# AdaLN block: mLSTM token mixer followed by a routed mixture of experts

A Trainium2 kernel in raw Bass, and a series of changes to it. Each change is traced through the code, then its result is given.

The kernel processes B batch rows in a software pipeline: each compute engine's `body(b, ...)` runs the expert steps of row b while finishing the mLSTM and gating of row b + 1 and starting row b + 2. The tensor engine makes the expert products in PSUM banks, the vector engine applies bias, ReLU and gate into `hg`, and the scalar and gpsimd engines split operands into high and low parts and do the activations and norms. Gate values are copied to `gate_rows`, stored to `gates_d`, and broadcast over the partitions into one of two `gate_bc` buffers in four expert groups, `CHUNKS`. All ordering between engines is by explicit semaphores such as `s_grow`, `s_gst`, `s_gbc` and `s_hg`, whose thresholds grow with the row and step number. A preamble transposes the weights and computes the modulation columns `mods`.

## The inputs

The reference program's inputs, by name, type and shape:

~~~text
L0_attn_x: float32 [8, 512, 128]
L0_attn_norm_w: float32 [128]
L0_attn_Wq: float32 [64, 128]
L0_attn_Wk: float32 [64, 128]
L0_attn_Wv: float32 [64, 128]
L0_attn_wi_w: float32 [1, 128]
L0_attn_wi_b: float32 [1]
L0_attn_wf_w: float32 [1, 128]
L0_attn_wf_b: float32 [1]
L0_attn_Wo: float32 [64, 128]
L0_attn_bo: float32 [64]
L0_attn_Wout: float32 [128, 64]
L0_ffn_Wr: float32 [128, 8]
L0_ffn_br: float32 [8]
L0_ffn_W1: float32 [8, 128, 256]
L0_ffn_b1: float32 [8, 256]
L0_ffn_W2: float32 [8, 256, 128]
L0_ffn_b2: float32 [8, 128]
L0_c: float32 [8, 128]
L0_wmod: float32 [128, 768]
~~~

## The kernel

This version passes the check below. Parts that the changes do not touch are left out, as marked.

~~~python
import concourse.bass as bass
from concourse import mybir
from contextlib import ExitStack
def adaln_mlstm_moe_kernel(
    nc: bass.Bass,
    x_in: bass.AP,
    norm_w: bass.AP,
    Wq: bass.AP,
    Wk: bass.AP,
    Wv: bass.AP,
    wi_w: bass.AP,
    wi_b: bass.AP,
    wf_w: bass.AP,
    wf_b: bass.AP,
    Wo: bass.AP,
    bo: bass.AP,
    Wout: bass.AP,
    Wr: bass.AP,
    br: bass.AP,
    W1: bass.AP,
    b1: bass.AP,
    W2: bass.AP,
# ... lines 23 to 26 left out
):
# ... lines 28 to 30 left out
    ALU = mybir.AluOpType
    ACT = mybir.ActivationFunctionType
    P = 128
    B, T, D = x_in.shape
    DH = Wq.shape[0]
    E = Wr.shape[1]
    FF = W1.shape[2]
    NT = T // P
    NU = FF // P
    N = E * NU
    LAG = 3
    NMOD = wmod.shape[1] // D
    LN_EPS, RMS_EPS = 1e-5, 1e-6
    SCALE = float(DH) ** -0.5
    FAR = 1e30
    NZ = DH + 2
    NVO = NZ + DH
    NS = DH + 1
    LO, LO2 = 32, 64
    GK = P
    R_C, R_B1, R_WI, R_WF, R_NORM, R_END = 0, B, B + E * NU, B + E * NU + 1, B + E * NU + 2, B + E * NU + 3
    WIDTH = [T - P * j for j in range(NT)]
    START = [sum(WIDTH[:j]) for j in range(NT)]
    NW = sum(WIDTH)
    CONSTS = 8 + E
    POOL_STEPS = (1, 8, 9, 10, 11, 12, 13, 14, 15)
    BEFORE_LAST_STEPS = (1, 8, 12, 13, 15)
    LAST_STEPS = (1, 4, 6, 8, 10, 12)
    WIDE_FILL = {8: 1, 9: 1, 10: 1, 11: 1, 12: 1, 13: 2}
    CHUNKS = ((0, 1), (1, 2), (2, 4), (4, E))
    ctx = ExitStack()
    with ctx:
        def sb(name, shape, dt=fp32):
            return ctx.enter_context(nc.sbuf_tensor(name, shape, dt))
        def sem(name):
            return ctx.enter_context(nc.semaphore(name))
        ident = sb("ident", [P, P])
        ones = sb("ones", [P, P])
        tri = sb("tri", [P, P])
        far = sb("far", [P, P])
        mean_col = sb("mean_col", [P, 1])
        neg_row = sb("neg_row", [1, T])
        iota_e = sb("iota_e", [P, E])
        minus_half = sb("minus_half", [P, NT])
        mask_e = sb("mask_e", [P, N, E])
        small_rows = sb("small_rows", [R_END, D])
        qk_raw = sb("qk_raw", [2 * DH, D])
        vo_raw = sb("vo_raw", [2 * DH, D])
        wout_raw = sb("wout_raw", [D, DH])
        wmod_sb = sb("wmod_sb", [D, NMOD * D])
        w1_raw = sb("w1_raw", [D, E, FF])
        w2_raw = sb("w2_raw", [P, E, NU, D])
        b2_raw = sb("b2_raw", [GK, D])
        wr_sb = sb("wr_sb", [D, E])
# ... lines 85 to 99 left out
        w1_lo = sb("w1_lo", [D, E, FF], fp32r)
        w2_hi = sb("w2_hi", [P, E, NU, D], fp32r)
        w2_lo = sb("w2_lo", [P, E, NU, D], fp32r)
        neg_b1 = sb("neg_b1", [P, N])
        b1_sel = sb("b1_sel", [P, N, LO2 + E])
        b2_parts3 = sb("b2_parts3", [GK, D], fp32r)
        x_all = sb("x_all", [P, B * T])
        h2_hi = sb("h2_hi", [D, 2 * T], fp32r)
        h2_lo = sb("h2_lo", [D, 2 * T], fp32r)
        gate_rows = sb("gate_rows", [LO2 + E, T])
        gateT = sb("gateT", [GK, 2 * T], fp32r)
        gate_bc = [sb(f"gate_bc{k}", [P, E, T]) for k in range(2)]
        gates_d = nc.dram_tensor("gates_d", [B, E * T], fp32).ap()
        stats = [sb(f"stats{k}", [P, NT, 6]) for k in range(2)]
        mv = [sb(f"mv{k}", [P, NT, 2]) for k in range(2)]
        var_eps = [sb(f"var_eps{k}", [P, NT]) for k in range(2)]
        rstd = [sb(f"rstd{k}", [P, NT]) for k in range(2)]
        xn = [sb(f"xn{k}", [P, NT, D]) for k in range(2)]
        hT = sb("hT", [D, T])
        h_ga = sb("h_ga", [D, T])
        sq = sb("sq", [D, T])
        ms_eps = sb("ms_eps", [P, NT])
        rms = sb("rms", [P, NT])
        rms2 = sb("rms2", [P, NT])
        rms_inv = sb("rms_inv", [P, NT])
# ... lines 125 to 156 left out
        bank = [ctx.enter_context(nc.psum_tensor(f"bank{k}", [P, 512], fp32)) for k in range(8)]
        up_bank, b2_bank = bank[0:4], bank[4]
        bA, bB, bC = bank[5], bank[6], bank[7]
        s_small = sem("s_small")
        s_wqko = sem("s_wqko")
# ... lines 162 to 173 left out
        s_wT = sem("s_wT")
        s_cols = sem("s_cols")
        s_tanhc = sem("s_tanhc")
        s_silu = sem("s_silu")
        s_mod = sem("s_mod")
        s_proj = sem("s_proj")
        s_dve0 = sem("s_dve0")
        s_mods = sem("s_mods")
        s_diag = sem("s_diag")
        s_gab = sem("s_gab")
        s_wga = sem("s_wga")
        s_zero = sem("s_zero")
        s_gz = sem("s_gz")
        s_mask0 = sem("s_mask0")
        s_b1 = sem("s_b1")
        s_b2w = sem("s_b2w")
        s_b2s = sem("s_b2s")
        s_b2z = sem("s_b2z")
        s_b2h = sem("s_b2h")
        s_b2l = sem("s_b2l")
        s_whi = sem("s_whi")
        s_wlo = sem("s_wlo")
        s_st = [sem(f"s_st{k}") for k in range(2)]
        s_mv = [sem(f"s_mv{k}") for k in range(2)]
        s_ve = [sem(f"s_ve{k}") for k in range(2)]
# ... lines 199 to 269 left out
        def vzo(j, start, stop):
            o = j % 2 * NVO
            return (bA, bB)[j // 2][:, o + start:o + stop]
        def gate_bank(start):
            return bank[3] if start else bB
        def y_banks(b):
            return ((bB, 0, T // 2), (bA, T // 2, T)) if b == B - 1 else ((bank[4], 0, T),)
        FIRST_GATE_BANK = {0: bank[4], B - 1: bA}
        block = ctx.enter_context(nc.Block())
        x_v = x_in.rearrange("b (j p) d -> b p j d", p=P)
        out_v = out.rearrange("b (j p) d -> b p j d", p=P)
        def row(ap, b):
            return ap[:, bass.ds(b * T, T)]
        def row2(ap, b):
            return ap[:, b % 2 * T:(b % 2 + 1) * T]
        def bcast(ap, n):
            return ap.unsqueeze(2).to_broadcast([ap.shape[0], ap.shape[1], n])
        def wait_apart(eng, of, value):
            eng.wait_ge(of, value)
        def pool_steps(b):
            return LAST_STEPS if b == B - 1 else BEFORE_LAST_STEPS if b == B - 2 else POOL_STEPS
        def los(b, n, by_pool):
            whole = sum(1 for r in range(b) for m in range(N) if (m in pool_steps(r)) == by_pool)
            return whole + sum(1 for m in range(n + 1) if (m in pool_steps(b)) == by_pool)
        def last_turns(body):
            body(B - 3, True, True, False, lambda n: True)
            body(B - 2, True, False, False, lambda n: True)
            body(B - 1, False, False, False, lambda n: n < N)
        @block.sync
        def _(sp):
            def load_x(b, n, of):
                sp.dma_start(x_all[:, b * T:(b + n) * T].rearrange("p (j d) -> p j d", j=n * NT),
                             x_v[b:b + n].rearrange("b p j d -> p b j d").rearrange("p b j d -> p (b j) d")).then_inc(of, 16)
            sp.dma_start(small_rows[R_C:R_C + B, :], c_in).then_inc(s_small, 16)
            sp.dma_start(small_rows[R_B1:R_WI, :], b1.rearrange("e (u f) -> (e u) f", f=P)).then_inc(s_small, 16)
            sp.dma_start(small_rows[R_WI:R_WF, :], wi_w).then_inc(s_small, 16)
            load_x(0, 1, s_x0)
            sp.dma_start(wout_raw[:, :], Wout).then_inc(s_wqko, 16)
            sp.dma_start(wmod_sb[:, :], wmod).then_inc(s_wmod, 16)
            load_x(1, 1, s_x_row1)
            sp.dma_start(wr_sb[:, :], Wr).then_inc(s_bc, 16)
            sp.dma_start(zb_bc[:, 0:1], wi_b.partition_broadcast(P)).then_inc(s_bc, 16)
            sp.dma_start(zb_bc[:, 1:2], wf_b.partition_broadcast(P)).then_inc(s_bc, 16)
            sp.dma_start(bo_bc[:, :], bo.partition_broadcast(P)).then_inc(s_bc, 16)
            sp.dma_start(br_bc[:, :], br.partition_broadcast(P)).then_inc(s_bc, 16)
            sp.dma_start(w1_raw[:, :, :], W1.rearrange("e h f -> h e f")).then_inc(s_w1, 16)
            sp.dma_start(w2_raw[:, :, :, :].rearrange("f e u h -> f (e u) h"),
                         W2.rearrange("e (u f) h -> f (e u) h", f=P)).then_inc(s_w2, 16)
            sp.dma_start(b2_raw[0:E, :], b2).then_inc(s_b2, 16)
            sp.dma_start(b2_raw[LO:LO + E, :], b2).then_inc(s_b2, 16)
            sp.dma_start(b2_raw[LO2:LO2 + E, :], b2).then_inc(s_b2, 16)
            load_x(2, B - 2, s_x_rest)
            def gates_out(b):
                sp.wait_ge(s_grow, b + 1)
                sp.dma_start(gates_d[b].rearrange("(e t) -> e t", e=E), gate_rows[0:E, :]).then_inc(s_gst, 16)
                if b >= 2:
                    sp.wait_ge(s_hg, (b - 1) * N)
                sp.wait_ge(s_gst, 16 * (b + 1))
                for k, (lo, hi) in enumerate(CHUNKS):
                    if k == 0 and b in FIRST_GATE_BANK:
                        continue
                    sp.dma_start(gate_bc[b % 2][:, lo:hi, :].rearrange("p e t -> p (e t)"),
                                 gates_d[b, lo * T:hi * T].partition_broadcast(P)).then_inc(s_gbc[k], 16)
            gates_out(0)
            for b in range(B):
                if b + 1 < B:
                    gates_out(b + 1)
                halves = y_banks(b)
                for k, (bank_, c0, c1) in enumerate(halves):
                    sp.wait_ge(s_o, b + 1 + k)
                    sp.dma_start(out_v[b, :, c0 // P:c1 // P, :],
                                 row(x_all, b)[:, c0:c1].rearrange("p (j d) -> p j d", d=D)).then_inc(s_out, 16)
            sp.wait_ge(s_out, 16 * (B + 1))
        @block.gpsimd
        def _(pool):
# ... lines 345 to 365 left out
            def norm(k, b, first=False):
                wait_apart(pool, s_mv[k], b + 1)
                g.tensor_scalar(var_eps[k][:, :], mv[k][:, :, 1], LN_EPS, None, ALU.add).then_inc(s_ve[k], 1)
                if k == 0 and not first:
                    wait_apart(pool, s_xT, b)
                g.tensor_tensor(xn[k][:, :, :], row(x_all, b).rearrange("p (j d) -> p j d", j=NT),
                                bcast(mv[k][:, :, 0], D), ALU.subtract).then_inc(s_xc[k], 1)
                pool.wait_ge(s_ve[k], b + 1)
                g.tensor_tensor(rstd[k][:, :], var_eps[k][:, :], minus_half[:, :], ALU.pow).then_inc(s_rs[k], 1)
                pool.wait_ge(s_xc[k], b + 1)
                wait_apart(pool, s_rs[k], b + 1)
                g.tensor_tensor(xn[k][:, :, :], xn[k][:, :, :], bcast(rstd[k][:, :], D), ALU.mult).then_inc(s_xn[k], 1)
            def body(b, end, start, ahead, live, opening=False):
                m1, m2 = b + 1, b + 2
                for t in range(LAG, N + LAG):
                    if t == 7 and end:
                        norm(1, m1)
                    if t == 8 and start:
                        pool.wait_ge(s_mse, m2 + 1)
                        g.tensor_tensor(rms[:, :], ms_eps[:, :], minus_half[:, :], ALU.pow).then_inc(s_rms, 1)
                    if t == (11 if opening else 5) and ahead:
                        norm(0, b + 3)
                    if t == 10 and end:
                        pool.wait_ge(s_h2, m1 + 1)
                        pool.wait_ge(s_h2hi, m1 + 1)
                        g.tensor_tensor(row2(h2_lo, m1), h2T[:, :], row2(h2_hi, m1).bitcast(fp32), ALU.subtract).then_inc(s_h2lo, 1)
                    if live(t - 1) and (t - 1) % N in pool_steps(b):
                        k = (t - 1) % 4
                        pool.wait_ge(s_hghi, b * N + t)
                        g.tensor_tensor(hg_lo[k][:, :], hg[k][:, :], hg_hi[k][:, :].bitcast(fp32), ALU.subtract).then_inc(s_lo_pool, 1)
            norm(0, 0, first=True)
            g.memset(b1_sel[:, :, :], 0.0).then_inc(s_mask0, 1)
            g.memset(mask_e[:, :, :], 0.0).then_inc(s_mask0, 1)
            pool.wait_ge(s_mask0, 2)
            g.affine_select(out=mask_e[:, :, :], in_=mask_e[:, :, :], compare_op=ALU.not_equal, fill=1.0, base=0,
                            pattern=[[1, E], [0, NU], [-1, E]], channel_multiplier=0).then_inc(s_mask0, 1)
            body(-2, False, True, True, lambda n: False)
            body(-1, True, True, True, lambda n: n >= N, opening=True)
            for b in range(B - 3):
                body(b, True, True, True, lambda n: True)
            last_turns(body)
        @block.scalar
        def _(act):
            a = nc.scalar
            act.dma_start(small_rows[R_WF:R_NORM, :], wf_w).then_inc(s_small, 16)
            act.dma_start(small_rows[R_NORM:R_END, :], norm_w.rearrange("(a n) -> a n", a=1)).then_inc(s_small, 16)
            act.dma_start(qk_raw[0:DH, :], Wq).then_inc(s_wqko, 16)
            act.dma_start(qk_raw[DH:2 * DH, :], Wk).then_inc(s_wqko, 16)
            act.wait_ge(s_cols, 1)
            a.activation(tanh_c[:, :], cols[:, R_C:R_C + B], ACT.Tanh, scale=0.5).then_inc(s_tanhc, 1)
            act.wait_ge(s_mods, 1)
            act.wait_ge(s_dve0, 3)
            def weights(p, j):
                last = a.activation(ew[:, START[j]:START[j] + P], mb[:, j, :], ACT.Exp, bias=a_col[:, j:j + 1], scale=-1.0)
                if j < NT - 1:
                    last = a.activation(ew[:, START[j] + P:START[j] + WIDTH[j]], bB[:, P * (j + 1):T],
                                        ACT.Exp, bias=a_col[:, j:j + 1], scale=-1.0)
                last.then_inc(s_E, 1)
            def body(b, end, start, ahead, live, weights_hi=False, opening=False):
                m1, m2 = b + 1, b + 2
                for t in range(LAG, N + LAG):
                    if t == 10 and end:
                        a.activation(row2(h2_hi, m1), bC[:, :], ACT.Identity, bias=mods[:, 3, bass.ds(m1, 1)],
                                     scale=mods[:, 4, bass.ds(m1, 1)]).then_inc(s_h2hi, 1)
                    if t == 7 and start:
                        act.wait_ge(s_qk, m2 + 1)
                        a.activation(kk[DH:2 * DH, :], bB[DH:2 * DH, :], ACT.Copy)
                        a.activation(qq[0:DH, :], bB[0:DH, :], ACT.Copy).then_inc(s_qkT, 1)
                        act.wait_ge(s_qkT, m2 + 1)
                        a.activation(qz[DH:2 * DH, :], qq[0:DH, :], ACT.Copy).then_inc(s_qz, 1)
                    if live(t - 1):
                        k = (t - 1) % 4
                        act.wait_ge(s_hg, b * N + t)
                        a.activation(hg_hi[k][:, :], hg[k][:, :], ACT.Copy).then_inc(s_hghi, 1)
                    if t == N and (opening or b == B - 2):
                        act.wait_ge(s_gfirstT, sorted(FIRST_GATE_BANK).index(m1) + 1)
                        a.activation(gate_bc[m1 % 2][:, 0, :], FIRST_GATE_BANK[m1][:, :], ACT.Copy).then_inc(s_gfirst, 1)
                    if weights_hi and t == 7:
                        act.wait_ge(s_w1, 16)
                        a.activation(w1_hi[:, :, :], w1_raw[:, :, :], ACT.Copy).then_inc(s_whi, 1)
                        act.wait_ge(s_w2, 16)
                        a.activation(w2_hi[:, :, :, :], w2_raw[:, :, :, :], ACT.Copy).then_inc(s_whi, 1)
                    if t == 4 and end:
                        act.wait_ge(s_hhT, m1 + 1)
                        a.activation(hhT[:, :], bB[0:DH, :], ACT.Copy).then_inc(s_hhc, 1)
                    if t == 5 and start:
                        act.wait_ge(s_xT, m2 + 1)
                        a.activation(hT[:, :], bA[:, :], ACT.Identity, bias=mods[:, 0, bass.ds(m2, 1)],
                                     scale=mods[:, 1, bass.ds(m2, 1)]).then_inc(s_hT, 1)
                    if t == 6 and start:
                        a.activation(sq[:, :], bA[:, :], ACT.Square, bias=mods[:, 0, bass.ds(m2, 1)],
                                     scale=mods[:, 1, bass.ds(m2, 1)]).then_inc(s_sq, 1)
                    if t == 8 and start:
                        a.activation(h_ga[:, :], hT[:, :], ACT.Copy, scale=mods[:, 2, bass.ds(m2, 1)]).then_inc(s_hga, 1)
                    if t == 9 and end:
                        act.wait_ge(s_x2T, m1 + 1)
                        a.activation(h2T[:, :], bC[:, :], ACT.Identity, bias=mods[:, 3, bass.ds(m1, 1)],
                                     scale=mods[:, 4, bass.ds(m1, 1)]).then_inc(s_h2, 1)
                    if t == 10 and start:
                        act.wait_ge(s_zo, m2 + 1)
                        a.activation(th[:, :, :], zo[:, :, :], ACT.Tanh, scale=0.5).then_inc(s_th, 1)
                    if t == 12 and end:
                        act.wait_ge(s_td, m1 + 1)
                        a.activation(top_e2[:, :], top_d[:, :], ACT.Exp).then_inc(s_te, 1)
                    if t == (N - 2 if start else N - 3) and end:
                        act.wait_ge(s_gT, m1 + 1)
                        if m1 >= 1:
                            act.wait_ge(s_gst, 16 * m1)
                            act.wait_ge(s_glo, m1)
                        a.activation(gate_rows[:, :], gate_bank(start)[0:LO2 + E, :], ACT.Copy).then_inc(s_grow, 1)
                    if start and t in (14, 15, 16):
                        if t == 14:
                            act.wait_ge(s_mask, m2 + 1)
                        if t == 16:
                            weights(m2, 3)
                        weights(m2, t - 14)
                    if t == (N if opening else N - 1) and end:
                        act.wait_ge(s_grow, m1 + 1)
                        a.activation(row2(gateT, m1)[0:LO2 + E, :], gate_rows[:, :], ACT.Copy).then_inc(s_ghi, 1)
                if live(N - 1):
                    for k, (y, c0, c1) in enumerate(y_banks(b)):
                        act.wait_ge(s_dn, b * N + N + k)
                        a.activation(y_sb[:, c0:c1], y[:, c0:c1], ACT.Copy, scale=mods[:, 5, bass.ds(b, 1)]).then_inc(s_ysb, 1)
            body(-2, False, True, True, lambda n: False, weights_hi=True)
            body(-1, True, True, True, lambda n: n >= N, opening=True)
            for b in range(B - 3):
                body(b, True, True, True, lambda n: True)
            last_turns(body)
        @block.vector
        def _(dve):
            v = nc.vector
            def norm_stats(k, b):
                for j in range(NT):
                    last = v.bn_stats(stats[k][:, j, :], x_all[:, bass.ds(b * T + j * P, P)])
                last.then_inc(s_st[k], 1)
            def norm_aggr(k, b):
                wait_apart(dve, s_st[k], b + 1)
                for j in range(NT):
                    last = v.bn_aggr(mv[k][:, j, :], stats[k][:, j, :])
                last.then_inc(s_mv[k], 1)
            v.memset(gates[:, :, :], 0.0).then_inc(s_gz, 1)
            v.memset(gateT[:, :].bitcast(fp32), 0.0).then_inc(s_zero, 1)
            dve.wait_ge(s_colsT, 1)
            v.tensor_copy(cols[:, :], bank[0][:, 0:R_END]).then_inc(s_cols, 1)
            dve.wait_ge(s_tanhc, 1)
            v.scalar_tensor_tensor(silu_c[:, :], tanh_c[:, :], 1.0, cols[:, R_C:R_C + B], ALU.add, ALU.mult).then_inc(s_silu, 1)
            dve.wait_ge(s_x0, 16)
            norm_stats(0, 0)
            norm_aggr(0, 0)
            dve.wait_ge(s_wT, 1)
            nw = cols[:, R_NORM:R_NORM + 1]
            v.tensor_scalar(wqk[:, :], bank[1][:, 0:2 * DH], nw, SCALE, ALU.mult, ALU.mult)
            v.tensor_scalar(wvzo[:, 0:DH], bank[2][:, 0:DH], nw, None, ALU.mult)
            v.tensor_scalar(wvzo[:, DH:NZ], cols[:, R_WI:R_WF + 1], nw, None, ALU.mult)
            v.tensor_scalar(wvzo[:, NZ:NVO], bank[2][:, DH:2 * DH], nw, None, ALU.mult)
            v.tensor_copy(woutT[:, :], bank[3][0:DH, 0:D]).then_inc(s_proj, 1)
            dve.wait_ge(s_mod, 1)
            md = bank[4][:, 0:NMOD * B].rearrange("p (m b) -> p m b", m=NMOD)
            for m in (3, 0):
                v.tensor_scalar(mods[:, m, :], md[:, m, :], 0.5, None, ALU.mult)
                last = v.tensor_scalar(mods[:, m + 1, :], md[:, m + 1, :], 0.5, 1.0, ALU.mult, ALU.add)
            last.then_inc(s_mods, 1)
            for n, m in enumerate((2, 5)):
                v.tensor_scalar(sign_g[:, n, :], md[:, m, :], 0.0, 1.0, ALU.is_ge, ALU.mult)
                v.tensor_scalar(mods[:, m, :], md[:, m, :], 0.5, 0.25, ALU.mult, ALU.max)
                last = v.tensor_scalar(mag_g[:, n, :], md[:, m, :], -0.5, 0.25, ALU.mult, ALU.max)
            last.then_inc(s_dve0, 1)
            dve.wait_ge(s_dve0, 1)
            v.tensor_scalar(sign_g[:, :, :], sign_g[:, :, :], 2.0, -1.0, ALU.mult, ALU.add)
            v.tensor_tensor(mag_g[:, 0, :], mag_g[:, 0, :], mods[:, 2, :], ALU.max)
            v.tensor_tensor(mag_g[:, 1, :], mag_g[:, 1, :], mods[:, 5, :], ALU.max).then_inc(s_dve0, 1)
            dve.wait_ge(s_dve0, 2)
            v.tensor_tensor(mods[:, 2, :], sign_g[:, 0, :], mag_g[:, 0, :], ALU.mult)
            v.tensor_tensor(mods[:, 5, :], sign_g[:, 1, :], mag_g[:, 1, :], ALU.mult).then_inc(s_dve0, 1)
            dve.wait_ge(s_const, CONSTS)
            def row_diag():
                dve.wait_ge(s_dve0, 3)
                v.tensor_tensor(diag_ga[:, :, :], ident[:, :].unsqueeze(1).to_broadcast([P, B, D]),
                                bcast(mods[:, 2, :], D), ALU.mult).then_inc(s_diag, 1)
            def row_weights():
                dve.wait_ge(s_gab, 2)
                for n in range(2):
                    v.scalar_tensor_tensor(wout_ga[:, 4 * n:4 * n + 4, :],
                                           bank[n][0:DH, :].rearrange("p (b d) -> p b d", b=4), 0.5,
                                           woutT[:, :].unsqueeze(1).to_broadcast([DH, 4, D]),
                                           ALU.mult, ALU.mult).then_inc(s_wga, 1)
            def b1_parts():
                dve.wait_ge(s_mask0, 3)
                v.tensor_scalar(neg_b1[:, :], cols[:, R_B1:R_WI], -1.0, None, ALU.mult)
                for o in (0, LO, LO2):
                    last = v.tensor_tensor(b1_sel[:, :, o:o + E], mask_e[:, :, :], bcast(cols[:, R_B1:R_WI], E), ALU.mult)
                last.then_inc(s_b1, 1)
            def b2_sums():
                dve.wait_ge(s_b2w, 1)
                dve.wait_ge(s_b2, 48)
                for o in (0, LO, LO2):
                    last = v.tensor_tensor(b2_raw[o:o + E, :], b2_raw[o:o + E, :], b2_bank[o:o + E, 0:D], ALU.add)
                last.then_inc(s_b2s, 1)
            def b2_split():
                v.memset(b2_parts3[:, :].bitcast(fp32), 0.0).then_inc(s_b2z, 1)
                dve.wait_ge(s_b2z, 1)
                dve.wait_ge(s_b2s, 1)
                for o in (0, LO, LO2):
                    last = v.tensor_copy(b2_parts3[o:o + E, :], b2_raw[o:o + E, :])
                last.then_inc(s_b2h, 1)
                dve.wait_ge(s_b2h, 1)
                v.tensor_tensor(b2_parts3[LO2:LO2 + E, :], b2_raw[LO2:LO2 + E, :], b2_parts3[LO2:LO2 + E, :].bitcast(fp32),
                                ALU.subtract).then_inc(s_b2l, 1)
            def weights_lo(n, q):
                raw, hi, lo = ((w1_raw, w1_hi, w1_lo), (w2_raw, w2_hi, w2_lo))[n]
                dve.wait_ge(s_whi, n + 1)
                v.tensor_tensor(lo[:, 2 * q:2 * q + 2], raw[:, 2 * q:2 * q + 2], hi[:, 2 * q:2 * q + 2].bitcast(fp32),
                                ALU.subtract).then_inc(s_wlo, 1)
            def scores_times_weights(m, j):
                src = (bC[:, 0:T], bA[:, 0:WIDTH[1]], bC[:, 0:WIDTH[2]], bA[:, WIDTH[1]:T])[j]
                dve.wait_ge(s_E, m * NT + (1, 2, 4, 3)[j])
                dve.wait_ge(s_S, m * NT + (1, 3, 4, 3)[j])
                w = ew[:, START[j]:START[j] + WIDTH[j]]
                v.tensor_tensor(w, w, src, ALU.mult).then_inc(s_P, 1)
            def out_rows(b):
                for k, (y, c0, c1) in enumerate(y_banks(b)):
                    dve.wait_ge(s_yT, b + 1 + k)
                    x_row = row(x_all, b)[:, c0:c1]
                    src = bank[4] if k else bC
                    v.tensor_tensor(x_row, x_row, src[:, 0:c1 - c0], ALU.add).then_inc(s_o, 1)
            def body(b, end, start, ahead, live, first=False, opening=False):
                m1, m2 = b + 1, b + 2
                def middle(t):
                    if end:
# ... lines 595 to 600 left out
                        if t == 11:
                            dve.wait_ge(s_lgp, m1 + 1)
                            v.tensor_tensor(lg[:, :, :], bC[:, 0:NT * E].rearrange("p (j e) -> p j e", j=NT),
                                            br_bc[:, :].unsqueeze(1).to_broadcast([P, NT, E]), ALU.add).then_inc(s_lg, 1)
                        if t == 12:
                            dve.wait_ge(s_mx, m1 + 1)
# ... lines 607 to 628 left out
                def after(t):
# ... lines 630 to 649 left out
                    if end and t == 13:
# ... lines 651 to 656 left out
                        v.tensor_tensor(gates3, gate_a[:, :, :].unsqueeze(2).to_broadcast([P, NT, 3, E]),
                                        gate_b[:, :, :].unsqueeze(2).to_broadcast([P, NT, 3, E]), ALU.add).then_inc(s_gates, 1)
                    if start:
                        if t == 7:
# ... lines 661 to 680 left out
                        if t == 11:
                            dve.wait_ge(s_F, m2 + 1)
                            v.tensor_tensor(a_col[:, :], zg[:, :, 0], bA[:, F0:F0 + NT], ALU.subtract).then_inc(s_a, 1)
                        if t == (13 if opening else 12):
                            dve.wait_ge(s_aT, m2 + 1)
                            v.tensor_tensor_scan(m_row[0:1, :], bA[0:1, :], neg_row[0:1, :], -3e38, ALU.max, ALU.max).then_inc(s_M, 1)
                        if t == 13:
                            dve.wait_ge(s_Mb, m2 + 1)
                            v.tensor_tensor(mb[:, :, :], bB[:, :].rearrange("p (j t) -> p j t", j=NT),
                                            far[:, :].unsqueeze(1).to_broadcast([P, NT, P]), ALU.add).then_inc(s_mask, 1)
                        if t in (14, 15):
                            scores_times_weights(m2, t - 14)
                        if t == 16 and not opening:
                            scores_times_weights(m2, 3)
                            scores_times_weights(m2, 2)
                    if ahead and t == 4:
                        dve.wait_ge(s_xn[0], b + 3)
                        norm_aggr(0, b + 3)
                for t in range(LAG, N + LAG):
                    if b == B - 1 and t == LAG + 1:
                        out_rows(b - 1)
                    if opening and t == N:
                        scores_times_weights(m2, 3)
                        scores_times_weights(m2, 2)
                    if live(t):
                        n, k = t % N, t % 4
                        own = b if t < N else b + 1
                        if n < NU and own in FIRST_GATE_BANK:
                            dve.wait_ge(s_gfirst, sorted(FIRST_GATE_BANK).index(own) + 1)
                        elif n == 0:
                            dve.wait_ge(s_gbc[0], 16 * own)
                        elif n in [NU * lo for lo, hi in CHUNKS]:
                            dve.wait_ge(s_gbc[[NU * lo for lo, hi in CHUNKS].index(n)], 16 * (own + 1))
                        dve.wait_ge(s_up, b * N + (t + 1))
                        v.scalar_tensor_tensor(hg[k][:, :], up_bank[n % 4][:, :], neg_b1[:, n:n + 1],
                                               gate_bc[own % 2][:, n // NU, :], ALU.max, ALU.mult).then_inc(s_hg, 1)
                    if t == N + 1 and end:
                        dve.wait_ge(s_ghi, m1 + 1)
                        v.tensor_tensor(row2(gateT, m1)[LO:LO + E, :], gate_rows[LO:LO + E, :],
                                        row2(gateT, m1)[LO:LO + E, :].bitcast(fp32), ALU.subtract).then_inc(s_glo, 1)
                    if start or t not in (12, 13):
                        middle(t)
                    if live(t - 1) and (t - 1) % N not in pool_steps(b):
                        k = (t - 1) % 4
                        dve.wait_ge(s_hghi, b * N + t)
                        v.tensor_tensor(hg_lo[k][:, :], hg[k][:, :], hg_hi[k][:, :].bitcast(fp32), ALU.subtract).then_inc(s_lo_dve, 1)
                    if start or t not in (12, 13):
                        after(t)
                    if end and not start and t == 11:
# ... lines 730 to 738 left out
                    if first and t in (10, 11, 13, 17):
                        weights_lo(0, (10, 11, 13, 17).index(t))
                    if opening and t in (4, 6):
                        weights_lo(1, t - 4)
                        weights_lo(1, t - 3)
                    if opening and t == 6:
                        b2_sums()
                    if opening and t == 10:
                        b2_split()
                if start:
# ... lines 749 to 759 left out
            vz = [k[:, 0:2 * NVO].rearrange("p (j n) -> p j n", j=2) for k in (bA, bB)]
            iota_b = iota_e[:, :].unsqueeze(1).to_broadcast([P, NT, E])
            dve.wait_ge(s_bc, 80)
            dve.wait_ge(s_x_row1, 16)
            body(-2, False, True, True, lambda n: False, first=True)
            dve.wait_ge(s_x_rest, 16)
            body(-1, True, True, True, lambda n: n >= N, opening=True)
            for b in range(B - 3):
                body(b, True, True, True, lambda n: True)
            last_turns(body)
        @block.tensor
        def _(pe):
            t_ = nc.tensor
            pe.wait_ge(s_const, 3)
            pe.wait_ge(s_small, 80)
            t_.transpose(bank[0][:, 0:R_END], small_rows[:, :], ident[0:R_END, 0:R_END]).then_inc(s_colsT, 1)
            pe.wait_ge(s_wqko, 48)
            pe.wait_ge(s_wvo, 32)
            t_.transpose(bank[1][:, 0:2 * DH], qk_raw[:, :], ident[:, :])
            t_.transpose(bank[2][:, 0:2 * DH], vo_raw[:, :], ident[:, :])
            t_.transpose(bank[3][0:DH, 0:D], wout_raw[:, :], ident[:, :]).then_inc(s_wT, 1)
            pe.wait_ge(s_silu, 1)
            pe.wait_ge(s_wmod, 16)
            for m in range(NMOD):
                last = t_.matmul(bank[4][:, m * B:(m + 1) * B], wmod_sb[:, m * D:(m + 1) * D], silu_c[:, :], start=True, stop=True)
            last.then_inc(s_mod, 1)
            pe.wait_ge(s_proj, 1)
            pe.wait_ge(s_const, CONSTS)
            def row_weights(n):
                pe.wait_ge(s_diag, 1)
                t_.matmul(bank[n][:, :], ones[:, :], diag_ga[:, 4 * n:4 * n + 4, :].rearrange("p b d -> p (b d)"),
                          start=True, stop=True).then_inc(s_gab, 1)
            def scores(j, dst):
                t_.matmul(dst, kk[:, j * P:(j + 1) * P], qq[:, j * P:T], start=True, stop=False)
                t_.matmul(dst, kk[:, j * P:(j + 1) * P], qz[:, j * P:T], start=False, stop=True).then_inc(s_S, 1)
            def chain(b, end, start, t):
# ... lines 796 to 836 left out
                if start:
                    if t == 11:
# ... lines 839 to 841 left out
                        F = bA[:, F0:F0 + NT]
# ... lines 843 to 871 left out
            def keep_busy(n):
                for _ in range(n):
                    t_.matmul(bank[3][:, 0:P], ident[:, :], ones[:, :], start=True, stop=True)
            def keep_busy_wide(n):
                for _ in range(n):
                    t_.matmul(bank[3][:, :], ident[:, :], w1_raw[:, 0:2, :].rearrange("p e f -> p (e f)"), start=True, stop=True)
            def b2_products(n0, n1):
                pe.wait_ge(s_b1, 1)
                pe.wait_ge(s_w2, 16)
                for n in range(n0, n1):
                    last = t_.matmul(b2_bank[0:LO2 + E, 0:D], b1_sel[:, n, :], w2_raw[:, n // NU, n % NU, :],
                                     start=n == 0, stop=n == N - 1)
                if n1 == N:
                    last.then_inc(s_b2w, 1)
            def first_gates(b):
                pe.wait_ge(s_grow, b + 1)
                t_.matmul(FIRST_GATE_BANK[b][:, :], ones[0:1, :], gate_rows[0:1, :], start=True, stop=True).then_inc(s_gfirstT, 1)
            def y_transposes(b):
                for k, (y, c0, c1) in enumerate(y_banks(b)):
                    pe.wait_ge(s_ysb, b + 1 + k)
                    dst = bank[4] if k else bC
                    for c in range(c0, c1, P):
                        last = t_.transpose(dst[:, c - c0:c - c0 + P], y_sb[:, c:c + P], ident[:, :])
                    last.then_inc(s_yT, 1)
            def body(b, end, start, ahead, live, first=False, opening=False):
                for t in range(LAG, N + LAG):
                    if b == B - 2 and t == N - 1:
# ... lines 899 to 909 left out
                    if live(t):
# ... lines 911 to 916 left out
                        if t == N and not opening:
                            pe.wait_ge(s_h2lo, own + 1)
                        if b * N + t >= 4:
                            pe.wait_ge(s_hg, b * N + (t - 3))
                        if t == N - 1 and end and start:
                            pe.wait_ge(s_grow, b + 2)
                        w_hi, w_lo = (w[:, e, u * P:(u + 1) * P] for w in (w1_hi, w1_lo))
                        hx, hl, dst = row2(h2_hi, own), row2(h2_lo, own), up_bank[n % 4][:, :]
# ... lines 925 to 927 left out
                    if live(t - LAG):
# ... lines 929 to 935 left out
                        if n == 0 and b in FIRST_GATE_BANK:
                            pe.wait_ge(s_gfirst, sorted(FIRST_GATE_BANK).index(b) + 1)
                        for part, (y, c0, c1) in enumerate(y_banks(b)):
                            t_.matmul(y[:, c0:c1], w_hi, hg_hi[k][:, c0:c1], start=n == 0, stop=False)
# ... lines 940 to 992 left out
_INS = ["L0_attn_x", "L0_attn_norm_w", "L0_attn_Wq", "L0_attn_Wk", "L0_attn_Wv", "L0_attn_wi_w", "L0_attn_wi_b",
        "L0_attn_wf_w", "L0_attn_wf_b", "L0_attn_Wo", "L0_attn_bo", "L0_attn_Wout", "L0_ffn_Wr", "L0_ffn_br",
        "L0_ffn_W1", "L0_ffn_b1", "L0_ffn_W2", "L0_ffn_b2", "L0_c", "L0_wmod"]
def kernel(**inputs):
# ... lines 997 to 1002 left out
    for name in _INS:
        a = _np.ascontiguousarray(inputs[name])
        arrays[f"in_{name}_dram"] = a
        args.append(nc.dram_tensor(f"in_{name}_dram", a.shape, _mybir.dt.from_np(a.dtype), kind="ExternalInput").ap())
    shape = inputs["L0_attn_x"].shape
    args.append(nc.dram_tensor("out_0_dram", shape, _mybir.dt.float32, kind="ExternalOutput").ap())
# ... lines 1009 to 1012 left out
~~~

## The check

Each version is built for the chip and then run in the instruction-level simulator with its race detector on. The run must end, and the outputs must be finite and agree with the reference within bounds. A version can fail by a data race (a PSUM bank conflict among them), a semaphore race, a deadlock, NaN or inf, wrong values, a read of memory that it has not written, or a refusal by the build. The simulator fills memory that was never written with NaN and refuses most reads of bytes that still belong to an earlier tile.

## Change 1, to the kernel above

~~~diff
--- before.py
+++ after.py
@@ -66,6 +66,7 @@
             return ctx.enter_context(nc.semaphore(name))
         ident = sb("ident", [P, P])
         ones = sb("ones", [P, P])
+        warm = sb("warm", [P, P])
         tri = sb("tri", [P, P])
         far = sb("far", [P, P])
         mean_col = sb("mean_col", [P, 1])
@@ -183,6 +184,7 @@
         s_gab = sem("s_gab")
         s_wga = sem("s_wga")
         s_zero = sem("s_zero")
+        s_warm = sem("s_warm")
         s_gz = sem("s_gz")
         s_mask0 = sem("s_mask0")
         s_b1 = sem("s_b1")
@@ -414,7 +416,6 @@
             act.wait_ge(s_cols, 1)
             a.activation(tanh_c[:, :], cols[:, R_C:R_C + B], ACT.Tanh, scale=0.5).then_inc(s_tanhc, 1)
             act.wait_ge(s_mods, 1)
-            act.wait_ge(s_dve0, 3)
             def weights(p, j):
                 last = a.activation(ew[:, START[j]:START[j] + P], mb[:, j, :], ACT.Exp, bias=a_col[:, j:j + 1], scale=-1.0)
                 if j < NT - 1:
@@ -456,6 +457,8 @@
                         a.activation(sq[:, :], bA[:, :], ACT.Square, bias=mods[:, 0, bass.ds(m2, 1)],
                                      scale=mods[:, 1, bass.ds(m2, 1)]).then_inc(s_sq, 1)
                     if t == 8 and start:
+                        if m2 == 0:
+                            act.wait_ge(s_dve0, 3)
                         a.activation(h_ga[:, :], hT[:, :], ACT.Copy, scale=mods[:, 2, bass.ds(m2, 1)]).then_inc(s_hga, 1)
                     if t == 9 and end:
                         act.wait_ge(s_x2T, m1 + 1)
@@ -503,6 +506,7 @@
                 for j in range(NT):
                     last = v.bn_aggr(mv[k][:, j, :], stats[k][:, j, :])
                 last.then_inc(s_mv[k], 1)
+            v.memset(warm[:, :], 0.0).then_inc(s_warm, 1)
             v.memset(gates[:, :, :], 0.0).then_inc(s_gz, 1)
             v.memset(gateT[:, :].bitcast(fp32), 0.0).then_inc(s_zero, 1)
             dve.wait_ge(s_colsT, 1)
@@ -770,14 +774,21 @@
         @block.tensor
         def _(pe):
             t_ = nc.tensor
+            def warm_up(n):
+                for _ in range(n):
+                    t_.matmul(bank[6][:, 0:P], warm[:, :], warm[:, :], start=True, stop=True)
+            pe.wait_ge(s_warm, 1)
+            warm_up(6)
             pe.wait_ge(s_const, 3)
             pe.wait_ge(s_small, 80)
             t_.transpose(bank[0][:, 0:R_END], small_rows[:, :], ident[0:R_END, 0:R_END]).then_inc(s_colsT, 1)
+            warm_up(4)
             pe.wait_ge(s_wqko, 48)
             pe.wait_ge(s_wvo, 32)
             t_.transpose(bank[1][:, 0:2 * DH], qk_raw[:, :], ident[:, :])
             t_.transpose(bank[2][:, 0:2 * DH], vo_raw[:, :], ident[:, :])
             t_.transpose(bank[3][0:DH, 0:D], wout_raw[:, :], ident[:, :]).then_inc(s_wT, 1)
+            warm_up(4)
             pe.wait_ge(s_silu, 1)
             pe.wait_ge(s_wmod, 16)
             for m in range(NMOD):
~~~

The change has the vector engine zero a new buffer `warm`, adds `warm_up` matmuls on it into `bank[6]`, and moves the scalar engine's `s_dve0` wait to its first `h_ga` step. Two things are to be checked: whether every scalar read of `mods` ahead of the moved wait is covered by `s_mods`, and whether the `warm_up` writes to `bank[6]` are ordered against every other access to that bank.

`for m in (3, 0):` writes rows 3, 4, 0 and 1 of `mods`, and its last instruction raises `s_mods`. Rows 2 and 5 get their final values with the third increment of `s_dve0`. The scalar engine keeps `act.wait_ge(s_mods, 1)` ahead of its bodies. In `body(-2, ...)` it reads rows 0 and 1 at `t == 5` and `t == 6`. Row 2 is first read at `t == 8`, where `m2 == 0` puts `act.wait_ge(s_dve0, 3)` directly before it. Row 5 is read later on the same queue, so each read follows its writer.

`warm` is zeroed by the vector engine's first instruction, and the tensor engine waits for `s_warm`. The 6 + 4 + 4 matmuls into `bank[6]`, which is `bB`, all precede the matmul that raises `s_mod`. The Trainium skill's TensorE page states that matmuls complete in program order, so `s_mod` covers all fourteen. The vector engine passes `dve.wait_ge(s_mod, 1)` having read banks 0 to 3, and then raises `s_mods`, which holds the scalar engine. Later tensor writes to `bB` follow in program order. Every access to the bank is ordered.

Verdict: it passes the check.

Result: the version passed the check.

## Change 2, to the kernel above

~~~diff
--- before.py
+++ after.py
@@ -328,8 +328,8 @@
                 for k, (lo, hi) in enumerate(CHUNKS):
                     if k == 0 and b in FIRST_GATE_BANK:
                         continue
-                    sp.dma_start(gate_bc[b % 2][:, lo:hi, :].rearrange("p e t -> p (e t)"),
-                                 gates_d[b, lo * T:hi * T].partition_broadcast(P)).then_inc(s_gbc[k], 16)
+                    for e in range(lo, hi):
+                        sp.dma_start(gate_bc[b % 2][:, e, :], gate_rows[e:e + 1, :].unsqueeze(1).to_broadcast([1, P, T])).then_inc(s_gbc[k], 16)
             gates_out(0)
             for b in range(B):
                 if b + 1 < B:
~~~

The change fills `gate_bc` with one broadcast DMA per expert, read directly from `gate_rows`, in place of one per chunk read from `gates_d`. Two things are to be checked: whether the scalar engine's wait before it rewrites `gate_rows` covers every DMA that reads it, and whether the vector engine's `s_gbc` thresholds are reached only once all transfers of the chunk have landed.

The scalar engine rewrites `gate_rows` for row 1 behind `act.wait_ge(s_gst, 16 * m1)` and `s_glo`. `s_gst` counts the store to `gates_d`, and `sp.wait_ge(s_gst, 16 * (b + 1))` puts that store ahead of the new broadcasts, so its count says nothing about them. What remains is the scalar engine's `s_hg` wait, which rests on the vector engine's own `s_gbc` waits.

`CHUNKS[2]` is `(2, 4)`: row 0 now issues two DMAs, for experts 2 and 3, and each adds 16 to `s_gbc[2]`. The vector engine still waits for `16 * (own + 1)`. `keep_busy_wide` fills 512 columns from two experts, so FF is 256 and NU is 2, and the wait stands at `n == 4`. It asks for 16 of 32, which either transfer can supply.

Steps 4 to 7 then read `gate_bc[0][:, 2, :]` and `gate_bc[0][:, 3, :]` with no further `s_gbc` wait, so a row that has not landed can be used on the chip as well. This is `t == 4` of `body(0, ...)`; the uncovered rewrite stands at `t == 14`, behind `s_hg` of 14, and comes later.

Verdict: it fails with a semaphore race.

Result: the version failed with a semaphore race.

~~~text
SemaphoreRace: DVE (I-1333) waits for semaphore $205 s_gbc2 >= 16, which can be met by SP (I-74) (incremented it to 16) and also by SP (I-75) (incremented it to 32): on hardware the wait may pass after either.
~~~

## Change 3, on top of change 1

~~~diff
--- before.py
+++ after.py
@@ -322,16 +322,14 @@
             sp.dma_start(b2_raw[LO2:LO2 + E, :], b2).then_inc(s_b2, 16)
             load_x(2, B - 2, s_x_rest)
             def gates_out(b):
-                sp.wait_ge(s_grow, b + 1)
-                sp.dma_start(gates_d[b].rearrange("(e t) -> e t", e=E), gate_rows[0:E, :]).then_inc(s_gst, 16)
                 if b >= 2:
                     sp.wait_ge(s_hg, (b - 1) * N)
-                sp.wait_ge(s_gst, 16 * (b + 1))
+                sp.wait_ge(s_grow, b + 1)
                 for k, (lo, hi) in enumerate(CHUNKS):
                     if k == 0 and b in FIRST_GATE_BANK:
                         continue
-                    sp.dma_start(gate_bc[b % 2][:, lo:hi, :].rearrange("p e t -> p (e t)"),
-                                 gates_d[b, lo * T:hi * T].partition_broadcast(P)).then_inc(s_gbc[k], 16)
+                    for e in range(lo, hi):
+                        sp.dma_start(gate_bc[b % 2][:, e, :], gate_rows[e:e + 1, :].unsqueeze(1).to_broadcast([1, P, T])).then_inc(s_gbc[k], 16)
             gates_out(0)
             for b in range(B):
                 if b + 1 < B:
@@ -385,7 +383,7 @@
                     if t == 8 and start:
                         pool.wait_ge(s_mse, m2 + 1)
                         g.tensor_tensor(rms[:, :], ms_eps[:, :], minus_half[:, :], ALU.pow).then_inc(s_rms, 1)
-                    if t == (11 if opening else 5) and ahead:
+                    if t == (11 if opening else 9 if b == -2 else 5) and ahead:
                         norm(0, b + 3)
                     if t == 10 and end:
                         pool.wait_ge(s_h2, m1 + 1)
~~~

The change drops the `gates_d` round trip from `gates_out`, broadcasts each expert's row from `gate_rows` into `gate_bc` by its own DMA, and runs one gpsimd `norm` later. Two things are to be checked: whether `s_gst` reaches every value the scalar engine waits for before rewriting `gate_rows`, and whether the vector engine's `s_gbc` thresholds imply that every expert of the chunk has landed.

The deleted store to `gates_d` carried `.then_inc(s_gst, 16)`, one increment per row. The scalar engine keeps `act.wait_ge(s_gst, 16 * m1)` for `m1 >= 1`, so it asks for 16 in `body(0, ...)` at `t == N - 2`. With that store gone the count does not come, row 1 never enters `gate_rows`, and `gates_out(1)` stays behind `s_grow`. Row 0 has `m1` equal to 0 and skips this wait, so its own broadcasts are issued.

For row 0, chunk `(2, 4)` issues two DMAs on `s_gbc[2]`, 16 each, 32 in all. The vector engine's threshold is still `16 * (own + 1)`, which is 16. `keep_busy_wide` fits two experts in 512 columns, so NU is 2 and the wait stands at `n == 4`, which is `t == 4` of `body(0, ...)`. Expert 2's transfer or expert 3's can meet it.

The vector engine then goes on to expert 3 at `n == 6` without another `s_gbc` wait, with nothing to show that its row has landed. The `s_gst` standstill sits at `t == 14`, behind `s_hg` of 14, so this ambiguous wait is reached first. Moving `norm(0, 1)` touches neither buffer.

Verdict: it fails with a semaphore race.

Result: the version failed with a semaphore race.

~~~text
SemaphoreRace: DVE (I-1318) waits for semaphore $206 s_gbc2 >= 16, which can be met by SP (I-72) (incremented it to 16) and also by SP (I-73) (incremented it to 32): on hardware the wait may pass after either.
~~~

## Change 4, on top of change 1

~~~diff
--- before.py
+++ after.py
@@ -110,7 +110,6 @@
         gate_rows = sb("gate_rows", [LO2 + E, T])
         gateT = sb("gateT", [GK, 2 * T], fp32r)
         gate_bc = [sb(f"gate_bc{k}", [P, E, T]) for k in range(2)]
-        gates_d = nc.dram_tensor("gates_d", [B, E * T], fp32).ap()
         stats = [sb(f"stats{k}", [P, NT, 6]) for k in range(2)]
         mv = [sb(f"mv{k}", [P, NT, 2]) for k in range(2)]
         var_eps = [sb(f"var_eps{k}", [P, NT]) for k in range(2)]
@@ -322,16 +321,14 @@
             sp.dma_start(b2_raw[LO2:LO2 + E, :], b2).then_inc(s_b2, 16)
             load_x(2, B - 2, s_x_rest)
             def gates_out(b):
-                sp.wait_ge(s_grow, b + 1)
-                sp.dma_start(gates_d[b].rearrange("(e t) -> e t", e=E), gate_rows[0:E, :]).then_inc(s_gst, 16)
                 if b >= 2:
                     sp.wait_ge(s_hg, (b - 1) * N)
-                sp.wait_ge(s_gst, 16 * (b + 1))
+                sp.wait_ge(s_grow, b + 1)
                 for k, (lo, hi) in enumerate(CHUNKS):
                     if k == 0 and b in FIRST_GATE_BANK:
                         continue
-                    sp.dma_start(gate_bc[b % 2][:, lo:hi, :].rearrange("p e t -> p (e t)"),
-                                 gates_d[b, lo * T:hi * T].partition_broadcast(P)).then_inc(s_gbc[k], 16)
+                    for e in range(lo, hi):
+                        sp.dma_start(gate_bc[b % 2][:, e, :], gate_rows[e:e + 1, :].unsqueeze(1).to_broadcast([1, P, T])).then_inc(s_gbc[k], 16)
             gates_out(0)
             for b in range(B):
                 if b + 1 < B:
@@ -385,7 +382,7 @@
                     if t == 8 and start:
                         pool.wait_ge(s_mse, m2 + 1)
                         g.tensor_tensor(rms[:, :], ms_eps[:, :], minus_half[:, :], ALU.pow).then_inc(s_rms, 1)
-                    if t == (11 if opening else 5) and ahead:
+                    if t == (11 if opening else 9 if b == -2 else 5) and ahead:
                         norm(0, b + 3)
                     if t == 10 and end:
                         pool.wait_ge(s_h2, m1 + 1)
@@ -473,7 +470,9 @@
                     if t == (N - 2 if start else N - 3) and end:
                         act.wait_ge(s_gT, m1 + 1)
                         if m1 >= 1:
-                            act.wait_ge(s_gst, 16 * m1)
+                            for c, (lo, hi) in enumerate(CHUNKS):
+                                if c or m1 > 1:
+                                    act.wait_ge(s_gbc[c], 16 * (hi - lo) * (m1 if c else m1 - 1))
                             act.wait_ge(s_glo, m1)
                         a.activation(gate_rows[:, :], gate_bank(start)[0:LO2 + E, :], ACT.Copy).then_inc(s_grow, 1)
                     if start and t in (14, 15, 16):
@@ -714,7 +713,8 @@
                         elif n == 0:
                             dve.wait_ge(s_gbc[0], 16 * own)
                         elif n in [NU * lo for lo, hi in CHUNKS]:
-                            dve.wait_ge(s_gbc[[NU * lo for lo, hi in CHUNKS].index(n)], 16 * (own + 1))
+                            c = [NU * lo for lo, hi in CHUNKS].index(n)
+                            dve.wait_ge(s_gbc[c], 16 * (CHUNKS[c][1] - CHUNKS[c][0]) * (own + 1))
                         dve.wait_ge(s_up, b * N + (t + 1))
                         v.scalar_tensor_tensor(hg[k][:, :], up_bank[n % 4][:, :], neg_b1[:, n:n + 1],
                                                gate_bc[own % 2][:, n // NU, :], ALU.max, ALU.mult).then_inc(s_hg, 1)
~~~

The change removes `gates_d`, broadcasts each expert's row from `gate_rows` into `gate_bc` by its own DMA, rewrites the waits on `s_gbc`, and runs one gpsimd `norm` later. Two things are to be checked: whether the vector engine's `s_gbc` thresholds match the increments of each chunk, and whether the scalar engine's `s_gbc` waits cover all earlier reads of `gate_rows` with counts that are reached.

`weights_lo` walks eight experts in pairs, so the chunks hold 1, 1, 2 and 4, and each expert's DMA adds 16. Chunks 1 to 3 rise by 16, 32 and 64 per row, and the new threshold asks for the full total through row `own`. `s_gbc[0]` skips row 0, so row `own` brings it to `16 * own`, the threshold kept. Row `own + 1` cannot add early: `sp.wait_ge(s_grow, b + 1)` holds its DMAs until `gate_rows` is rewritten.

Before writing row `m1`, the scalar engine asks for `m1` rows on chunks 1 to 3 and `m1 - 1` on chunk 0, which is every broadcast of rows 0 to `m1 - 1`. `s_glo` covers the vector engine's read, and `s_gfirst` ahead of step 0 covers `first_gates(0)`. The counts are reached: at `t == 14`, or 13 without `start`, the scalar engine has passed `s_hg` of `b * N + t`, so the vector engine is past `n == 8`, the last chunk's wait.

`norm(0, 1)` now follows the `rms` step; the vector engine's printed wait for `s_xn[0]` of 2 stands in `body(-1, ...)`, and the opening body already runs `norm(0, 2)` after its own `rms` step. None of the printed waits closes a circle.

Verdict: it passes the check.

Result: the version passed the check.
